# A change to a kernel

A Trainium2 kernel in raw Bass. Each change is traced through the code before it is run; then its result is given, and at the end why.

## The kernel

This version passes the check below. Parts that the changes do not touch are left out, as marked.

~~~python
from contextlib import ExitStack
import concourse.bass as bass
from concourse import mybir
f32, bf16, i32, i16 = mybir.dt.float32, mybir.dt.bfloat16, mybir.dt.int32, mybir.dt.int16
ALU = mybir.AluOpType
ACT = mybir.ActivationFunctionType
AX = mybir.AxisListType
ENG = mybir.EngineType
P = 128
CH = 16
GR = 4
TABLES = 8
# ... lines 13 to 15 left out
def gnn_kernel(nc, x, src, dst, ea, ew, w0, b0, g0, be0, wq, bq, wk, bk, wv, bv, we, wskip, bskip,
               g1, be1, w2, b2, w3, wself, out):
    N, F = x.shape
    E = src.shape[0]
    ED = ea.shape[1]
    assert F == P
    W = (N + P - 1) // P
    NP = W * P
    T = (E + P - 1) // P
    PB = (T + W - 1 + P - 1) // P
    PC = PB * P
# ... lines 27 to 29 left out
    FX = F + X1
# ... lines 31 to 34 left out
    REST = N - FULL * P
    BLK = [(b, min(4, W - b)) for b in range(0, W, 4)]
    NB = len(BLK)
# ... lines 38 to 40 left out
    FW = N // 2
    FP = T + FW - 1
    NBK = (FP + 63) // 64
    FB = NBK // 2
    assert FB * P == FP and FP == NBK * 64
    FA = (FW + P - 1) // P
    J = 2 * W
    HB = 16
    AK = W + 2
    def dram(name, shape, dt):
        return nc.dram_tensor(name, shape, dt).ap()
    W1 = W + 1
    ROWS = P * W1
    def by_partition(t):
        return t.rearrange("(p w) f -> p w f", p=P)
    src_t, dst_all = dram("src_tiles", [PC, P], i32), dram("dst_tiles", [PC + 1, P], i32)
# ... lines 57 to 71 stand in the diff
            return ctx.enter_context(nc.sbuf_tensor(name, shape, dt))
        def sem(name):
            return ctx.enter_context(nc.semaphore(name))
        X = sb("X", [P, W, F])
        NH = max(W * F, CH * FX + CH * P + 13 * P + GR * P // 2)
        NR1 = max((3 * W * FX + 1) // 2, 5 * CH * P, 4 * PC, FB * 2 * P, (3 * W * P + 1) // 2, 2 * TABLES * 4 * P)
# ... lines 78 to 94 stand in the diff
        iota = sb("iota", [P, P])
        row = sb("row", [P, 1])
        ident = sb("ident", [P, P])
# ... lines 98 to 100 left out
        zeros = sb("zeros", [P, P])
# ... lines 102 to 109 left out
        C = sb("C", [P, FX])
        VX = sb("VX", [P, X1])
        VXT = sb("VXT", [X1, P])
# ... lines 113 to 119 stand in the diff
        rows_ea = HT[:, 0:2 * P * ED].rearrange("p (u a) -> p u a", u=2)
        rows_srcf = pairs(HT[:, 2 * P * ED:2 * P * ED + PC])
        prep = sb("prep", [P, 4 * PB + 3 * (W - 1)])
        last, pair, wof, negw = (prep[:, i * PB:(i + 1) * PB] for i in range(4))
# ... lines 124 to 136 left out
        at = P + 5
        attr_s = R2[:, at:at + CH * ED].rearrange("p (c a) -> p c a", a=ED)
        at += CH * ED
        place_s, src_s, dst_s = (R2[:, at + k * CH:at + (k + 1) * CH].bitcast(i32) for k in range(3))
# ... lines 141 to 147 stand in the diff
        mcol = sb("mcol", [P, NBK])
        node0 = sb("node0", [1, NBK], i32)
        at = 0
# ... lines 151 to 157 left out
        at = (at + FA * FB + 1) // 2
# ... lines 159 to 162 left out
        part, part_i = R2[:, 6 * P:6 * P + 1], R2[:, 6 * P + 1:6 * P + 2].bitcast(i32)
# ... lines 164 to 174 left out
        cb, r1b, htb = accflat.bitcast(bf16), r1.bitcast(bf16), HT.bitcast(bf16)
        val_c, sl_c = cb[:, 0:FP], cb[:, FP:2 * FP]
# ... lines 177 to 180 left out
        nl, nw, nl_i, nw_i = (R2[:, k * NBK:(k + 1) * NBK] for k in range(4))
# ... lines 182 to 192 left out
        QT = accflat[:, 0:NP]
# ... lines 194 to 196 left out
        at = CH * FX
# ... lines 198 to 205 left out
        pick = hflat[:, at:at + GR * P // 2].bitcast(bf16)[0:3 * GR, :].rearrange("r (j n) -> r j n", j=GR)
        at += GR * P // 2
        assert at <= NH
# ... lines 209 to 229 stand in the diff
            return psum[:, b, :].rearrange("p (k f) -> p k f", f=P)
        def dep(s):
            return psum[:, s // 3, (s % 3) * FX:(s % 3 + 1) * FX]
# ... lines 233 to 253 left out
        s_frow = sem("fine_rows_gathered")
        s_fval = sem("fine_rows_are_numbers")
        s_ft = sem("fine_rows_transposed")
        s_ftv = sem("fine_values_copied")
        s_fts = sem("fine_sources_copied")
# ... lines 259 to 281 left out
        s_drow = sem("pair_rows_of_dst_gathered")
        s_rows = sem("pair_rows_gathered")
        s_srcf = sem("src_rows_are_numbers")
        s_eag = [sem("attr_rows_gathered0"), sem("attr_rows_gathered1")]
        s_eaw = [sem("attr_rows_stored0"), sem("attr_rows_stored1")]
        s_loc = sem("pair_rows_are_numbers")
# ... lines 288 to 296 stand in the diff
        s_dgr = sem("degree_roots")
        s_ln0 = sem("first_norm_done")
        s_lnc = sem("rows_centred")
        s_lnq = sem("rows_squared")
        s_lnv = sem("row_variances")
# ... lines 302 to 308 stand in the diff
        s_use = sem("rows_used")
        s_z = sem("sums_ready")
        s_tr = sem("block_transposed")
        s_trc = sem("block_copied")
# ... lines 313 to 343 left out
        s_et = sem("exponentials_transposed")
# ... lines 345 to 364 stand in the diff
        assert 0 < TAIL and 0 < REST
# ... lines 366 to 375 left out
        def load_windows(eng, first, n):
            return nc.values_load_multi_w_load_instructions(
                win[0:1, bass.ds(first, n)], engines=[eng], min_val=0, max_val=W - 1,
                skip_runtime_bounds_check_because="a count of at most W - 1 boundaries")[1]
# ... lines 380 to 390 left out
        def attention(eng, body):
# ... lines 392 to 396 left out
            for k in range(LAST, PC + LAST - 32 * TURNS, 2):
# ... lines 398 to 403 stand in the diff
                    body(i, u, *args)
        @block.sync
        def _(sp):
            sp.dma_start(dst_t.rearrange("r e -> (r e)")[0:E], dst).then_inc(s_padd, 16)
            sp.wait_ge(s_const, 1)
            for part, value in dst_fills:
                sp.dma_start(part, value).then_inc(s_padd, 16)
# ... lines 411 to 431 left out
            sp.dma_start(tile_rows[:, 0:P], dst_t).then_inc(s_pad, 16)
            sp.dma_start(tile_rows[:, P:2 * P], src_t).then_inc(s_pad, 16)
            sp.wait_ge(s_toff, 2)
            sp.dma_start(win_d.rearrange("(b p) a -> p b a", p=P), wofi[:, :].unsqueeze(2),
                         allow_slow_non_contiguous=True).then_inc(s_pw, 16)
            sp.wait_ge(s_loc, 1)
            sp.dma_start(loc_p.rearrange("(b p) e -> p b e", p=P), rows_locb).then_inc(s_pw, 16)
            sp.wait_ge(s_pw, 32)
            sp.dma_start(win[:, :], win_d.rearrange("r a -> a r")).then_inc(s_win, 16)
            for b in range(PB):
# ... lines 442 to 460 stand in the diff
            sp.dma_start(by_partition(table)[:, 0:W, :], H).then_inc(s_tab, 16)
            sp.wait_ge(s_att, 1)
            for u in range(2):
                sp.wait_ge(s_eaw[u], 16 * len(range(u, PB, 2)))
            def load_attention(i, u):
                sp.wait_ge(s_mem, i + CH * u + CH)
                rows = loc_p[bass.ds(i + CH * u, CH), :].rearrange("(a j) e -> a (j e)", a=1)
                sp.dma_start(locrow[:, u, :], rows.broadcast_to([P, CH * P])).then_inc(s_lr[u], 2 * CH)
                for h in range(0, CH, CH // 2):
                    sp.wait_ge(s_use, i + CH * u + h + CH // 2)
                    sp.dma_start(G_att[u][:, h:h + CH // 2, F + 1:FX],
                                 ea_p[bass.ds(i + CH * u + h, CH // 2), :].rearrange("j (e a) -> e j a", a=ED)
# ... lines 473 to 495 stand in the diff
            for b in range(NBK):
# ... lines 497 to 500 left out
            sp.dma_start(ACC[:, :, 0:F], agg_d[1][0:W * P, :].rearrange("(w p) f -> p w f", p=P)).then_inc(s_sum, 16)
            sp.wait_ge(s_moc, 5 * NB)
# ... lines 503 to 506 left out
        def _(pool):
# ... lines 508 to 511 left out
            with pool.If(load_flag(ENG.Pool) > 0):
# ... lines 513 to 518 left out
                with pool.Fori(0, PC - CH + 1, CH) as c:
# ... lines 520 to 526 left out
                    for j in range(CH):
                        at_place = bass.IndirectOffsetOnAxis(ap=place_s[:, j:j + 1], axis=0)
                        for k, t, a in ((0, dst_t.rearrange("r (e a) -> (r e) a", a=1), dst_s[:, j:j + 1]),
# ... lines 530 to 532 left out
                            pool.indirect_dma_start(out=t, out_offset=at_place, in_=a, in_offset=None).then_inc(s_put[k], 16)
                    for k in range(2):
                        pool.wait_ge(s_put[k], 32 * c + 32 * CH)
# ... lines 536 to 543 stand in the diff
                for b in range(PB):
                    tile = bass.IndirectOffsetOnAxis(ap=toff[:, b:b + 1], axis=0)
                    pool.indirect_dma_start(out=rows[:, b, :], out_offset=None, in_=t, in_offset=tile).then_inc(gathered, 16)
            pool.wait_ge(s_pade, ATTR_PADS)
            for b in range(PB):
# ... lines 549 to 553 left out
                pool.indirect_dma_start(out=rows_ea[:, b % 2, :], out_offset=None, in_=ea_t, in_offset=tile).then_inc(s_eag[b % 2], 16)
            def gather(i, u, rows, slots):
# ... lines 556 to 559 left out
                nc.gpsimd.tensor_copy(idx_f[:, u, :], idx_c[:, bass.ds(i + CH * u, CH)]).then_inc(s_idx, CH)
                for q in range(4):
# ... lines 562 to 565 left out
                    for j in range(4 * q, 4 * q + 4):
                        edge = bass.IndirectOffsetOnAxis(ap=idx_f[:, u, j:j + 1], axis=0)
                        pool.indirect_dma_start(out=slots[u][:, j, 0:F], out_offset=None, in_=rows,
                                                in_offset=edge).then_inc(s_g[4 * u + q], 16)
            pool.wait_ge(s_fd, 5)
# ... lines 571 to 577 stand in the diff
                pool.indirect_dma_start(out=fine_rows[:, b, :, :].rearrange("p k e -> p (k e)").bitcast(i32), out_offset=None,
                                        in_=tile_rows, in_offset=tile).then_inc(s_frow, 16)
            def add_nodes(l):
                for b in range(NBK):
                    first = pool.value_load(node0[0:1, b:b + 1], min_val=0, max_val=2 * FW - 2)
# ... lines 583 to 585 left out
                    pool.dma_start(agg_d[l][bass.ds(first, P), :], node_s[:, b % 2, :], accum_op=ALU.add).then_inc(s_pd, 16)
# ... lines 587 to 590 left out
            pool.wait_ge(s_tab, 32)
# ... lines 592 to 614 stand in the diff
            steps = [0]
            def step(ins):
                steps[0] += 1
                ins.then_inc(s_d, 1)
                v.wait_ge(s_d, steps[0])
            def tt(o, a, b, op):
                return v.tensor_tensor(o, a, b, op)
            def ts(o, a, s1, s2, op0, op1=ALU.bypass):
                return v.tensor_scalar(o, a, s1, s2, op0, op1)
            def reduce(o, a, op=ALU.add):
                return v.tensor_reduce(out=o, in_=a, op=op, axis=AX.X)
# ... lines 626 to 630 left out
            step(v.memset(zeros[:, :], 0.0))
            step(v.memset(far[:, :], FAR))
            step(v.memset(att[:, :, :], 0.0))
# ... lines 634 to 642 stand in the diff
                mean, var, dev, inv = (lns[:, k, :] for k in range(4))
                step(reduce(mean, X[:, :, :]))
                step(ts(mean, mean, 1.0 / F, None, ALU.mult))
# ... lines 646 to 776 left out
            v.wait_ge(s_drow, 16 * PB)
            step(tt(rows_loc, rows_dst.bitcast(i32), negw.unsqueeze(2).broadcast_to([P, PB, P]), ALU.add))
# ... lines 779 to 786 stand in the diff
            step(v.scalar_tensor_tensor(rows_srcf, local, float(W1), window, ALU.mult, ALU.add))
# ... lines 788 to 811 stand in the diff
                v.tensor_copy(val_c[:, 4 * g * P:(4 * g + n) * P], psum[:, g % 2, 0:n * P]).then_inc(s_ftv, 1)
            v.wait_ge(s_ftv, FG)
            v.wait_ge(s_fts, FG)
# ... lines 815 to 869 left out
            def batch_norm(l, use, gamma):
# ... lines 871 to 883 left out
                for b, (w0_, n) in enumerate(BLK):
                    v.wait_ge(s_bt, l * NB + b + 1)
                    full = n if w0_ + n < W else n - 1
                    if full:
                        o = X[:, w0_:w0_ + full, :]
                        ins = tt(o, o, bank4(4 + b % 2)[:, 0:full, :], ALU.add)
                    if full < n:
                        o = X[0:REST, FULL, :]
                        ins = tt(o, o, bank4(4 + b % 2)[0:REST, full, :], ALU.add)
                    ins.then_inc(s_btc, 1)
                v.wait_ge(s_btc, (l + 1) * NB)
            batch_norm(0, 0, cols[:, 1:2])
            layer_norm(1)
            v.sem_inc(s_h, 1)
# ... lines 898 to 904 stand in the diff
                v.wait_ge(s_qh, q + 1)
                high = Q3[:, 0, w0_:w0_ + n, :]
# ... lines 907 to 912 left out
            v.wait_ge(s_tab, 32)
            v.wait_ge(s_trc, 2 * NB)
# ... lines 915 to 989 left out
            v.wait_ge(s_acc, PC)
# ... lines 991 to 993 left out
            step(tt(ACC, ACC, den.unsqueeze(2).broadcast_to([P, W, FX]), ALU.mult))
            v.sem_inc(s_agn, 1)
# ... lines 996 to 1033 stand in the diff
                    o = X[:, w0_:w0_ + n, :]
                    tt(o, o, bank4(2 + b % 2)[:, 0:n, :], ALU.add).then_inc(s_moc, 1)
                v.wait_ge(s_moc, (use + 1) * NB)
# ... lines 1037 to 1050 left out
        def _(t):
            def mm(o, lhs_t, rhs, start=True, stop=True):
                return nc.tensor.matmul(o, lhs_t, rhs, start=start, stop=stop)
# ... lines 1054 to 1078 left out
            for a in range(FA):
                last_ins = mm(psum[:, 6, 2 * P:2 * P + FB], bnd_r[:, a, :], bnd_c[:, a, :], start=a == 0, stop=a == FA - 1)
# ... lines 1081 to 1085 left out
            for k in range(4):
                last_ins = mm(psum[:, 7, k * FB:(k + 1) * FB], spread[:, k, :], wof_f)
            last_ins.then_inc(s_hs, 1)
            PG = (PB + 3) // 4
            t.wait_ge(s_loc, 1)
            def to_columns(a, rows):
                for g in range(PG):
                    n = min(4, PB - 4 * g)
                    for j in range(n):
# ... lines 1095 to 1108 stand in the diff
                    t.wait_ge(s_ftv, g - 1)
                    t.wait_ge(s_fts, g - 1)
                for k, rows in enumerate((fine_dst, fine_src)):
                    for j in range(min(4, FB - 4 * g)):
                        last_ins = nc.tensor.transpose(bank4(2 * k + g % 2)[:, j, :], rows[:, 4 * g + j, :], ident[:, :])
                    last_ins.then_inc(s_ft, 1)
            t.wait_ge(s_fval, 2)
            for b in range(NBK):
                last_ins = mm(psum[:, 4, b:b + 1], in_pair[:, 64 * b:64 * b + 64, :].rearrange("p q d -> p (q d)"), ones_b[:, :])
            last_ins.then_inc(s_hs, 1)
            t.wait_ge(s_fval, 3)
            for b in range(NBK):
                last_ins = mm(psum[:, 5, 0:W], node_l[:, b, :], node_w[:, b, :], start=b == 0, stop=b == NBK - 1)
# ... lines 1122 to 1146 left out
            def transposes(use, view, rows=P):
                t.wait_ge(s_trc, use * NB)
                for b, (w0_, n) in enumerate(BLK):
                    if b >= 2:
                        t.wait_ge(s_trc, use * NB + b - 1)
                    for j in range(n):
                        last_ins = nc.tensor.transpose(bank4(b % 2)[0:rows, j, :], view(w0_ + j), ident[:, :])
                    last_ins.then_inc(s_tr, 1)
# ... lines 1155 to 1205 left out
            def attention_tensor(i, k):
# ... lines 1207 to 1233 left out
                if there(i, k + 2):
# ... lines 1235 to 1239 left out
                    for s in (s0, s0 + 1):
                        for part in range(3):
                            ins = mm(two(0, s, FX), member[:, s // CH, s % CH, :],
# ... lines 1243 to 1251 left out
            t.wait_ge(s_trc, 4 * NB)
            def attention_out(bank, w, n):
                nodes = slice(w * P, (w + n) * P)
                o = psum[:, bank, 0:n * P]
                mm(o, WT[:, 1, :], AGT[:, nodes], stop=False)
                mm(o, VXT[:, :], EXT[:, nodes], start=False, stop=False)
                return mm(o, WT[:, 2, :], HT[:, nodes], start=False)
            products(2, attention_out)
# ... lines 1260 to 1290 stand in the diff
                    mm(o, HT[:, (w + j) * P:(w + j + 1) * P], WT[:, 3, :], stop=False)
                    ins = mm(o, ones[0:1, :], b2row[:, :], start=False)
                return ins
            products(3, scattered_out)
            t.wait_ge(s_hsplit, 2)
            for b in range(NBK + 1):
# ... lines 1297 to 1301 left out
                if b >= 1:
                    merge(1, b - 1)
# ... lines 1304 to 1312 stand in the diff
                    mm(o, HT[:, (w + j) * P:(w + j + 1) * P], Wm[:, 5, :], stop=False)
                    ins = mm(o, H3T[:, (w + j) * P:(w + j + 1) * P], Wm[:, 6, :], start=False)
                return ins
            products(4, plain_out)
        @block.scalar
        def _(act):
            def activation(o, a, f, **kw):
                return nc.scalar.activation(o, a, f, **kw)
# ... lines 1321 to 1334 left out
            activation(WT[:, :, :], bank4(6), ACT.Copy).then_inc(s_wtc, 1)
            def layer_norm(l):
                act.wait_ge(s_lnc, l + 1)
                activation(HT[:, 0:NP], hflat[:, 0:NP], ACT.Square).then_inc(s_lnq, 1)
# ... lines 1339 to 1352 stand in the diff
                activation(sl_c[:, 4 * g * P:(4 * g + n) * P], psum[:, 2 + g % 2, 0:n * P], ACT.Copy).then_inc(s_fts, 1)
            act.wait_ge(s_dg, 1)
            activation(dinv[:, :], dinv[:, :], ACT.Sqrt).then_inc(s_dgr, 1)
            def copy_nodes(l, b):
# ... lines 1357 to 1360 left out
                activation(node_s[:, b % 2, :], psum[:, 6 + b % 2, 0:F], ACT.Copy).then_inc(s_me, 1)
            act.wait_ge(s_h, 1)
            activation(H3[:, :, 0, :], H, ACT.Copy).then_inc(s_hhi, 1)
            for b in range(NBK + 2):
                for u in range(8):
                    if b < NBK:
# ... lines 1367 to 1370 left out
                        units = psum[:, 2 * (u % 2):2 * (u % 2) + 2, :].rearrange("p b (q c) -> p (b q) c", c=P)[:, :, 0:J]
# ... lines 1372 to 1375 left out
            def copy_blocks(use, o, rows=P):
                for b, (w0_, n) in enumerate(BLK):
                    act.wait_ge(s_tr, use * NB + b + 1)
                    activation(o[:, w0_ * P:(w0_ + n) * P], psum[0:rows, b % 2, 0:n * P], ACT.Copy).then_inc(s_trc, 1)
# ... lines 1380 to 1433 left out
            copy_blocks(2, AGT)
            copy_blocks(3, EXT, rows=X1)
# ... lines 1436 to 1461 stand in the diff
        "L2_gnn_b", "L3_gnn_W", "L3_gnn_W_self"]
def kernel(**inputs):
# ... lines 1464 to 1478 left out
~~~

## The check

Each version is built for the chip and then run in the instruction-level simulator with its race detector on. The run must end, and the outputs must be finite and agree with the reference within bounds. A version can fail by a data race, a semaphore race, a deadlock, NaN or inf, wrong values, a read of memory that it has not written, or a refusal by the build. The simulator fills memory that was never written with NaN and refuses most reads of bytes that still belong to an earlier tile.

## Change 1, to the kernel above

~~~diff
--- before.py
+++ after.py
@@ -57,15 +57,13 @@
     dst_t = dst_all[0:PC, :]
     ew_t, ea_t = dram("weight_tiles", [PC, P], f32), dram("attr_tiles", [PC, P * ED], f32)
     ea_p = dram("attr_pairs", [PC, P * ED], f32)
-    src_p = dram("src_pairs", [PC, P], f32)
     loc_p = dram("local_dst_pairs", [PC, P], bf16)
     win_d = dram("window_of_pair", [PC, 1], i16)
-    ew_pc = dram("weight_columns", [P, PC], f32)
     table = dram("gather_table", [ROWS, F], f32)
     tile_rows = dram("tile_rows", [PC, 2 * P], i32)
     adj_d = dram("adjacency_blocks", [NBK, P, W * P], bf16)
+    val_d, sl_d = (dram(name, [P, FP], bf16) for name in ("pair_values", "pair_sources"))
     agg_d = [dram(f"node_sums{l}", [AK * P, F], f32) for l in range(2)]
-    sums = [dram(f"scattered_sums{k}", [ROWS, F], f32) for k in range(TABLES)]
     ctx = ExitStack()
     with ctx:
         def sb(name, shape, dt=f32):
@@ -78,17 +76,18 @@
         hflat = sb("H", [P, NH])[:, :]
         H = hflat[:, 0:W * F].rearrange("p (w f) -> p w f", f=F)
         HT = sb("HT", [P, max(NP, 2 * P * ED + PC, 2 * PC, 3 * CH * P)])[:, :]
-        accflat = sb("ACC", [P, max(W * FX, 2 * PC + FW + 1)])[:, :]
+        accflat = sb("ACC", [P, max(W * FX, 2 * PC + FW + 1, 3 * FP // 2)])[:, :]
         ACC = accflat[:, 0:W * FX].rearrange("p (w f) -> p w f", f=FX)
         r1 = sb("R1", [P, NR1])[:, :]
         R2 = sb("R2", [P, 2 * CH * P], f32)
         G = sb("G", [P, CH, FX])
-        loc_c = sb("loc_c", [P, PC])
-        idx_c = sb("idx_c", [P, PC], i32)
+        cols_pc = sb("cols_pc", [P, 2 * PC])[:, :]
+        idx_c, aux_c = cols_pc[:, 0:PC].bitcast(i32), cols_pc[:, PC:2 * PC]
+        nidx = sb("nidx", [P, NBK], i32)
+        l2 = sb("l2", [P, J * HB // 2 + 2 * P])[:, :]
         win = sb("win", [1, PC], i16)
         idx_f = sb("idx_f", [P, 2, CH], i32)
         col_f = sb("col_f", [P, 2, 3, CH])
-        aux_c = sb("aux_c", [P, PC])
         att = sb("att", [P, 5, CH])
         iota_i = sb("iota_i", [P, P], i32)
         iota_p = sb("iota_p", [P, 1], i32)
@@ -113,7 +112,7 @@
         r2b = R2[:, :].bitcast(bf16)
         def pairs(ap):
             return ap.rearrange("p (b e) -> p b e", e=P)
-        rows_src, rows_dst, rows_ew = (pairs(r1[:, k * PC:(k + 1) * PC]) for k in range(3))
+        rows_src, rows_dst = (pairs(r1[:, k * PC:(k + 1) * PC]) for k in range(2))
         rows_locb = pairs(r1[:, 3 * PC:3 * PC + PC // 2].bitcast(bf16))
         tile_dst = pairs(accflat[:, 0:PC])
         rows_loc = pairs(accflat[:, PC:2 * PC])
@@ -141,7 +140,6 @@
         ew_s = R2[:, at + 3 * CH:at + 4 * CH]
         cmp_k = R2[:, 0:K1 * PB].rearrange("p (k b) -> p k b", b=PB)
         cmp_p = R2[:, 0:K1 * PB].rearrange("p (b k) -> p b k", k=K1)
-        onehot = R2[:, :].rearrange("p (u j n) -> p u j n", u=2, j=CH)
         fine = sb("fine", [P, 3 * FB + NBK])
         toff_f, w98, wof_f = fine[:, 0:FB].bitcast(i32), fine[:, FB:2 * FB], fine[:, 2 * FB:3 * FB]
         node = fine[:, 3 * FB:3 * FB + NBK]
@@ -209,21 +207,28 @@
         winrow = R2[:, 0:PC // 2].bitcast(i16)
         qrem = R2[:, 0:6 * FX].rearrange("p (i f) -> p i f", f=FX)
         EXT = r1[0:X1, 0:NP]
-        srcrow = r1[:, 0:2 * CH * P].rearrange("p (u m) -> p u m", u=2)
-        same = r1[:, 2 * CH * P:4 * CH * P].rearrange("p (u j e) -> p u j e", u=2, j=CH)
-        cmb = r1[:, 4 * CH * P:5 * CH * P].rearrange("p (j e) -> p j e", e=P)
-        ysc = HT[:, 0:2 * CH * P].rearrange("p (u j f) -> p u j f", u=2, j=CH)
-        earlier = HT[:, 2 * CH * P:3 * CH * P].rearrange("p (j e) -> p j e", e=P)
-        blkbuf = r1[:, 0:2 * TABLES * 4 * P].rearrange("p (u k w f) -> p u k w f", u=2, k=TABLES, w=4)
+        FG = (FB + 3) // 4
+        ew_rows = [R2[:, b * P:(b + 1) * P] for b in range(2 * CH)]
+        ew_rows += [G[:, :, :].rearrange("p j f -> p (j f)")[:, b * P:(b + 1) * P] for b in range(FB - 2 * CH)]
+        BW = [o[:, 0:NP].rearrange("p (w c) -> p w c", w=W) for o in (r1, hflat)]
+        w_c = [cols_pc.bitcast(bf16)[:, 0:FP], r1b[:, 2 * NP:2 * NP + FP], cb[:, 2 * FP:3 * FP]]
+        at = NP + FP // 2
+        by_node = r1[:, at:at + 3 * 4 * P].rearrange("p (u m) -> p u m", u=3)
+        w_rem = r1[:, at:at + 2 * 4 * P].rearrange("p (u m) -> p u m", u=2)
+        assert at + 3 * 4 * P <= NR1 and FP // 2 + J * HB // 2 <= 2 * PC and 5 * J * HB <= 4 * CH * P
+        hot_s2 = G[:, :, :].rearrange("p j f -> p (j f)")[:, 0:P * HB].bitcast(bf16).rearrange("p (u g j q) -> p u g j q", u=2, g=HB // 2, j=P)
+        ramp2 = G[:, :, :].rearrange("p j f -> p (j f)")[:, P * HB:P * HB + P].bitcast(bf16).rearrange("p (j q) -> p j q", q=2)
+        pieces = [r2b[:, k * J * HB:(k + 1) * J * HB] for k in range(5)] + [cols_pc.bitcast(bf16)[:, FP:FP + J * HB]]
+        hot_w = [[o.rearrange("p (g j q) -> p g j q", g=HB // 2, j=J) for o in pieces[3 * u:3 * u + 3]] for u in range(2)]
+        hot_v2 = l2[:, 0:J * HB // 2].bitcast(bf16).rearrange("p (g j q) -> p g j q", g=HB // 2, j=J)
+        h_node = l2[:, J * HB // 2:J * HB // 2 + 2 * P].rearrange("p (u f) -> p u f", u=2)
         H3T = r1[:, 0:NP]
         AGT = hflat[:, 0:NP]
         unordered = sb("unordered", [P, 1], i32)
-        dump = sb("dump", [P, 1])
         junk = sb("junk", [P, 2, FX])
         parts = sb("parts", [P, 2, 3 * GR], bf16)
         rem_s = sb("rem_s", [P, 2, GR])
         picks = sb("picks", [P, GR])
-        lower = sb("lower", [P, P])
         psum = ctx.enter_context(nc.psum_tensor("psum", [P, 8, 512], f32))
         rows_ps = psum[0:3 * GR, 5, 2 * P:2 * P + P // 2].bitcast(bf16)
         def bank4(b):
@@ -288,9 +293,7 @@
         s_pw = sem("pair_rows_stored")
         s_win = sem("window_rows_loaded")
         s_pt = sem("pair_rows_transposed")
-        s_pta = sem("pair_columns_copied_by_scalar")
         s_ptd = sem("pair_columns_copied_by_vector")
-        s_ewp = sem("weight_columns_moved")
         s_d = sem("vector_step")
         s_deg = sem("degrees_summed")
         s_dg = sem("degrees_in_sbuf")
@@ -302,7 +305,6 @@
         s_lns = sem("row_deviations")
         s_h = sem("h_ready")
         s_tab = sem("gather_table_stored")
-        s_zero = sem("scattered_sums_zeroed")
         s_g = [sem(f"rows_gathered{k}") for k in range(8)]
         s_idx = sem("indices_placed")
         s_claim = sem("group_claimed")
@@ -345,20 +347,16 @@
         s_etc = sem("exponentials_copied")
         s_acc = sem("attention_added")
         s_agn = sem("attention_normalised")
-        s_sr = [sem("src_rows_loaded0"), sem("src_rows_loaded1")]
-        s_m2 = sem("same_and_weighted_written")
-        s_col = sem("columns_placed")
-        s_same = sem("equal_src_written")
-        s_ear = sem("earlier_edges_written")
-        s_small = sem("duplicates_step")
-        s_cm = sem("combination_ready")
-        s_cmc = sem("combination_copied")
-        s_y = sem("rows_to_scatter_ready")
-        s_yc = sem("rows_to_scatter_copied")
-        s_ix2 = sem("scatter_indices_ready")
-        s_clm2 = sem("scatter_claimed")
-        s_sc = [sem(f"scattered{k}") for k in range(TABLES)]
-        s_bl = [sem("sum_blocks_loaded0"), sem("sum_blocks_loaded1")]
+        s_vs = sem("pair_columns_moved")
+        s_hv = sem("value_one_hots_written")
+        s_wo = sem("weighted_one_hots_written")
+        s_wb = sem("weighted_adjacency_built")
+        s_we = sem("weighted_adjacency_copied")
+        s_hx = [sem("node_rows_gathered0"), sem("node_rows_gathered1")]
+        s_tt = sem("sources_turned")
+        s_te = sem("turned_sources_copied")
+        s_tm = sem("sources_multiplied")
+        s_ta = sem("sources_added")
         s_out = sem("output_stored")
         block = ctx.enter_context(nc.Block())
         TAIL = T * P - E
@@ -398,6 +396,11 @@
                 body(32 * TURNS, k)
         def two(bank, k, width):
             return psum[:, bank + k // 2 % 2, k % 2 * width:(k % 2 + 1) * width]
+        def groups_of(q):
+            b, i = q // 4, q % 4
+            if not 1 <= b <= NBK:
+                return range(0)
+            return range(NB * (b - 1) + NB * i // 4, NB * (b - 1) + NB * (i + 1) // 4)
         def loop(eng, body, n, *args, first=0):
             with eng.Fori(first, n - 2 * CH + 1, 2 * CH) as i:
                 for u in range(2):
@@ -442,19 +445,19 @@
                 sp.wait_ge(s_eag[b % 2], 16 * (b // 2 + 1))
                 sp.dma_start(ea_p[b * P:(b + 1) * P, :], rows_ea[:, b % 2, :]).then_inc(s_eaw[b % 2], 16)
             sp.wait_ge(s_srcf, 1)
-            sp.dma_start(src_p.rearrange("(b p) e -> p b e", p=P), rows_srcf).then_inc(s_pw, 16)
-            sp.wait_ge(s_pta, 2 * ((PB + 3) // 4))
-            sp.dma_start(ew_pc, aux_c[:, :]).then_inc(s_ewp, 16)
+            sp.wait_ge(s_ftv, FG)
+            sp.dma_start(val_d, val_c).then_inc(s_vs, 16)
+            sp.wait_ge(s_fts, FG)
+            sp.dma_start(sl_d, sl_c).then_inc(s_vs, 16)
             sp.wait_ge(s_h, 1)
             sp.dma_start(agg_d[0][0:W * P, :].rearrange("(w p) f -> p w f", p=P), H).then_inc(s_hinit, 16)
             for b in range(NBK):
                 sp.wait_ge(s_ev, 8 * b + 8)
                 sp.dma_start(adj_d[b], adj[:, b % 2].rearrange("p w c -> p (w c)")).then_inc(s_ast[b % 2], 16)
-                if b % 8 == 7 and b // 8 < TABLES:
-                    sp.dma_start(by_partition(sums[b // 8]), zeros[:, :].unsqueeze(1).broadcast_to([P, W1, F])).then_inc(s_zero, 16)
             sp.wait_ge(s_pd, 16 * NBK)
+            sp.wait_ge(s_vs, 32)
             sp.dma_start(ACC[:, :, 0:F], agg_d[0][0:W * P, :].rearrange("(w p) f -> p w f", p=P)).then_inc(s_sum, 16)
-            sp.wait_ge(s_pw, 48)
+            sp.wait_ge(s_pw, 32)
             sp.wait_ge(s_z, 1)
             sp.dma_start(winrow, win_d.rearrange("r a -> a r").broadcast_to([P, PC])).then_inc(s_win, 16)
             sp.wait_ge(s_h, 2)
@@ -473,23 +476,11 @@
                                  ).then_inc(s_ea[2 * u + 2 * h // CH], 2 * CH)
             loop(sp, load_attention, PC)
             sp.wait_ge(s_acc, PC)
-            sp.wait_ge(s_ewp, 16)
-            sp.dma_start(aux_c[:, :], ew_pc).then_inc(s_ewp, 16)
+            sp.wait_ge(s_trc, 4 * NB)
+            sp.dma_start(val_c, val_d).then_inc(s_vs, 16)
+            sp.dma_start(sl_c, sl_d).then_inc(s_vs, 16)
             sp.wait_ge(s_h, 3)
-            def load_src_rows(i, u):
-                sp.wait_ge(s_m2, i + CH * u + CH)
-                rows = src_p[bass.ds(i + CH * u, CH), :].rearrange("(a j) e -> a (j e)", a=1)
-                sp.dma_start(srcrow[:, u, :], rows.broadcast_to([P, CH * P])).then_inc(s_sr[u], 2 * CH)
-            loop(sp, load_src_rows, PC)
-            for k in range(TABLES):
-                sp.wait_ge(s_sc[k], 16 * PC // TABLES)
-            sp.wait_ge(s_y, 16 + PC)
-            for b, (w0_, n) in enumerate(BLK):
-                if b >= 2:
-                    sp.wait_ge(s_tr, 4 * NB + b - 1)
-                for k in range(TABLES):
-                    sp.dma_start(blkbuf[:, b % 2, k, 0:n, :],
-                                 by_partition(sums[k])[:, w0_:w0_ + n, :]).then_inc(s_bl[b % 2], 16)
+            sp.dma_start(by_partition(table)[:, 0:W, :], H).then_inc(s_tab, 16)
             sp.wait_ge(s_h, 4)
             for u in range(2):
                 sp.wait_ge(s_ast[u], 16 * (NBK // 2))
@@ -536,8 +527,7 @@
             pool.sem_inc(s_order, 1)
             pool.wait_ge(s_toff, 1)
             pool.sem_inc(s_claim, 1)
-            for t, rows, gathered in ((dst_t, rows_dst.bitcast(i32), s_drow), (src_t, rows_src.bitcast(i32), s_rows),
-                                      (ew_t, rows_ew, s_rows)):
+            for t, rows, gathered in ((dst_t, rows_dst.bitcast(i32), s_drow), (src_t, rows_src.bitcast(i32), s_rows)):
                 if t is src_t:
                     pool.wait_ge(s_pad, PADS)
                     pool.sem_inc(s_claim, 1)
@@ -571,7 +561,6 @@
             pool.wait_ge(s_pad, PADS + 32)
             pool.wait_ge(s_srcf, 1)
             pool.wait_ge(s_pw, 32)
-            pool.wait_ge(s_pta, 2 * ((PB + 3) // 4))
             pool.sem_inc(s_claim, 1)
             for b in range(FB):
                 tile = bass.IndirectOffsetOnAxis(ap=toff_f[:, b:b + 1], axis=0)
@@ -592,23 +581,16 @@
             for u in range(2):
                 gather(0, u, table, G_att)
             loop(pool, gather, PC, table, G_att, first=2 * CH)
-            def scatter(i, u):
-                for j in range(CH):
-                    if j == 0:
-                        pool.wait_ge(s_ix2, i + CH * u + CH)
-                    if j % 4 == 0:
-                        pool.wait_ge(s_yc, i + CH * u + j + 4)
-                    if u + j // TABLES > 0 or not isinstance(i, int):
-                        pool.wait_ge(s_sc[j % TABLES], (i + CH * u) * (16 // TABLES) + 16 * (j // TABLES))
-                    pool.sem_inc(s_clm2, 1)
-                    node = bass.IndirectOffsetOnAxis(ap=idx_f[:, u, j:j + 1], axis=0)
-                    pool.indirect_dma_start(out=sums[j % TABLES], out_offset=node, in_=ysc[:, u, j, :],
-                                            in_offset=None, compute_op=ALU.add).then_inc(s_sc[j % TABLES], 16)
-            pool.sem_inc(s_clm2, 32)
-            pool.wait_ge(s_zero, 16 * TABLES)
-            for u in range(2):
-                scatter(0, u)
-            loop(pool, scatter, PC, first=2 * CH)
+            pool.wait_ge(s_acc, PC)
+            for b in range(FB):
+                tile = bass.IndirectOffsetOnAxis(ap=toff_f[:, b:b + 1], axis=0)
+                pool.indirect_dma_start(out=ew_rows[b], out_offset=None, in_=ew_t, in_offset=tile).then_inc(s_frow, 16)
+            pool.wait_ge(s_tab, 48)
+            for b in range(NBK):
+                if b >= 2:
+                    pool.wait_ge(s_tm, NB * (b - 1))
+                nodes = bass.IndirectOffsetOnAxis(ap=nidx[:, b:b + 1], axis=0)
+                pool.indirect_dma_start(out=h_node[:, b % 2, :], out_offset=None, in_=table, in_offset=nodes).then_inc(s_hx[b % 2], 16)
             add_nodes(1)
         @block.vector
         def _(v):
@@ -634,9 +616,7 @@
             step(v.memset(X[:, FULL, :], 0.0))
             step(ts(ident[:, :], iota[:, :], row[:, 0:1], None, ALU.is_equal))
             step(v.tensor_copy(ident_b[:, :], ident[:, :]))
-            step(ts(lower[:, :], iota[:, :], row[:, 0:1], None, ALU.is_lt))
             step(ts(thr, iota[:, 0:K1], 1.0, float(P), ALU.add, ALU.mult))
-            step(ts(dump[:, :], row[:, :], float(W1), float(W), ALU.mult, ALU.add))
             step(ts(pair, iota[:, 0:PB], float(P), row[:, 0:1], ALU.mult, ALU.add))
             v.sem_inc(s_const, 1)
             def layer_norm(l):
@@ -779,8 +759,7 @@
             step(v.tensor_copy(rows_locb, rows_loc))
             v.sem_inc(s_loc, 1)
             PG = (PB + 3) // 4
-            v.wait_ge(s_pta, PG)
-            v.wait_ge(s_rows, 16 * 2 * PB)
+            v.wait_ge(s_rows, 16 * PB)
             window, local = rows_src.bitcast(i32), rows_dst.bitcast(i32)
             step(ts(local, window, P - 1, None, ALU.bitwise_and))
             step(ts(window, window, P.bit_length() - 1, None, ALU.logical_shift_right))
@@ -788,24 +767,24 @@
             v.sem_inc(s_srcf, 1)
             for g in range(PG):
                 n = min(4, PB - 4 * g)
-                v.wait_ge(s_pt, PG + g + 1)
+                v.wait_ge(s_pt, g + 1)
                 v.tensor_copy(idx_c[:, 4 * g * P:(4 * g + n) * P], psum[:, g, 0:n * P]).then_inc(s_ptd, 1)
             v.wait_ge(s_frow, 16 * FB)
             for u in range(2):
                 v.wait_ge(s_eaw[u], 16 * len(range(u, PB, 2)))
-            v.wait_ge(s_pw, 48)
+            v.wait_ge(s_ptd, PG)
             step(ts(fine_sw.bitcast(i32), fine_src.bitcast(i32), P.bit_length() - 1, None, ALU.logical_shift_right))
             step(ts(fine_src.bitcast(i32), fine_src.bitcast(i32), P - 1, None, ALU.bitwise_and))
             step(v.scalar_tensor_tensor(fine_dst, fine_dst.bitcast(i32), float(W), fine_sw.bitcast(i32), ALU.mult, ALU.add))
             step(tt(fine_dst, fine_dst, w98.unsqueeze(2).broadcast_to([P, FB, P]), ALU.subtract))
             step(v.tensor_copy(fine_src, fine_src.bitcast(i32)))
             v.sem_inc(s_fval, 1)
-            FG = (FB + 3) // 4
             step(ts(nl_i.bitcast(i32), node, 1.0, None, ALU.mult))
             step(ts(nw_i.bitcast(i32), nl_i.bitcast(i32), P.bit_length() - 1, None, ALU.logical_shift_right))
             step(ts(nl_i.bitcast(i32), nl_i.bitcast(i32), P - 1, None, ALU.bitwise_and))
             step(v.tensor_copy(nl, nl_i.bitcast(i32)))
             step(v.tensor_copy(nw, nw_i.bitcast(i32)))
+            step(v.scalar_tensor_tensor(nidx[:, :], nl, float(W1), nw, ALU.mult, ALU.add))
             for g in range(FG):
                 n = min(4, FB - 4 * g)
                 v.wait_ge(s_ft, 2 * g + 1)
@@ -898,7 +877,6 @@
             v.wait_ge(s_win, 32)
             same_w = R2[:, PC // 2:PC // 2 + PC - 1]
             step(tt(same_w, winrow[:, 1:PC], winrow[:, 0:PC - 1], ALU.is_equal))
-            v.wait_ge(s_ewp, 16)
             step(ts(aux_c[:, 1:PC], same_w, -2.0 * NOTHING, NOTHING, ALU.mult, ALU.add))
             step(v.memset(aux_c[:, 0:1], NOTHING))
             for q, (w0_, n) in enumerate(QB):
@@ -996,38 +974,49 @@
             batch_norm(1, 2, cols[:, 5:6])
             layer_norm(2)
             v.sem_inc(s_h, 1)
-            v.sem_inc(s_m2, 32)
-            v.wait_ge(s_ewp, 32)
-            v.sem_inc(s_small, CH)
-            def combine_vector(i, u):
-                p0 = i + CH * u
-                idx = idx_c[:, bass.ds(p0, CH)]
-                locf, ewf, idf = (col_f[:, u, k, :] for k in range(3))
-                v.wait_ge(s_cm, p0 + CH)
-                v.tensor_copy(locf, loc_c[:, bass.ds(p0, CH)])
-                v.tensor_copy(ewf, aux_c[:, bass.ds(p0, CH)])
-                v.tensor_copy(idf, idx).then_inc(s_col, CH)
-                v.wait_ge(s_sr[u], i + 2 * CH)
-                v.wait_ge(s_col, p0 + CH)
-                tt(same[:, u], pairs(srcrow[:, u, :]), idf.unsqueeze(2).broadcast_to([P, CH, P]), ALU.is_equal).then_inc(s_same, CH)
-                for j in range(CH):
-                    v.tensor_scalar(onehot[:, u, j, :], iota[:, :], locf[:, j:j + 1], ewf[:, j:j + 1],
-                                    ALU.is_equal, ALU.mult).then_inc(s_m2, 1)
-                v.wait_ge(s_same, p0 + CH)
-                v.wait_ge(s_small, CH + 4 * p0)
-                tt(earlier, same[:, u], lower[:, :].unsqueeze(1).broadcast_to([P, CH, P]), ALU.mult).then_inc(s_ear, CH)
-                v.wait_ge(s_ear, p0 + CH)
-                reduce(dup, earlier).then_inc(s_small, CH)
-                v.wait_ge(s_small, 4 * p0 + 2 * CH)
-                ts(dup, dup, 1.0, None, ALU.min).then_inc(s_small, CH)
-                ts(tgt, idf, -1.0, dump[:, 0:1], ALU.mult, ALU.add).then_inc(s_small, CH)
-                v.wait_ge(s_small, 4 * p0 + 4 * CH)
-                tt(tgt, tgt, dup, ALU.mult).then_inc(s_small, CH)
-                v.wait_ge(s_small, 4 * p0 + 5 * CH)
-                v.wait_ge(s_clm2, p0 + 24)
-                tt(idx_f[:, u, :], tgt, idf, ALU.add).then_inc(s_ix2, CH)
-            dup, tgt = att[:, 0, :], att[:, 1, :]
-            loop(v, combine_vector, PC)
+            v.wait_ge(s_trc, 4 * NB)
+            for g in range(FG):
+                n = min(4, FB - 4 * g) * P
+                at = slice(4 * g * P, 4 * g * P + n)
+                v.wait_ge(s_fts, FG + g + 1)
+                step(tt(w_rem[:, g % 2, 0:n], psum[:, 6 + g % 2, 0:n], w_c[0][:, at], ALU.subtract))
+                v.sem_inc(s_ftv, 1)
+                step(v.tensor_copy(w_c[1][:, at], w_rem[:, g % 2, 0:n]))
+                step(tt(w_c[2][:, at], w_rem[:, g % 2, 0:n], w_c[1][:, at], ALU.subtract))
+            step(v.tensor_copy(ramp2, iota[:, :].unsqueeze(2).broadcast_to([P, P, 2])))
+            v.wait_ge(s_vs, 64)
+            def add_sources(n):
+                w0_, k = BLK[n % NB]
+                o = HT[:, w0_ * P:(w0_ + k) * P]
+                v.wait_ge(s_tm, n + 1)
+                if n < NB:
+                    v.tensor_copy(o, psum[:, 6 + n % 2, 0:k * P]).then_inc(s_ta, 1)
+                else:
+                    v.wait_ge(s_ta, n - NB + 1)
+                    tt(o, o, psum[:, 6 + n % 2, 0:k * P], ALU.add).then_inc(s_ta, 1)
+            for q in range(4 * NBK + 5):
+                u, at = q % 2, slice(q * HB, (q + 1) * HB)
+                due = list(groups_of(q - 1))
+                twos = "p (g q) -> p g q"
+                if q < 4 * NBK:
+                    if q >= 2:
+                        v.wait_ge(s_wb, 2 * q - 2)
+                    tt(hot_s2[:, u], sl_c[:, at].rearrange(twos, q=2).unsqueeze(2).broadcast_to([P, HB // 2, P, 2]),
+                       ramp2.unsqueeze(1).broadcast_to([P, HB // 2, P, 2]), ALU.is_equal)
+                    if q >= 1:
+                        v.wait_ge(s_wo, q)
+                    tt(hot_v2, val_c[:, at].rearrange(twos, q=2).unsqueeze(2).broadcast_to([P, HB // 2, J, 2]),
+                       ramp2[:, 0:J, :].unsqueeze(1).broadcast_to([P, HB // 2, J, 2]), ALU.is_equal).then_inc(s_hv, 1)
+                for n in due[0:2]:
+                    add_sources(n)
+                if q < 4 * NBK:
+                    v.wait_ge(s_hv, q + 1)
+                    for k in range(3):
+                        ins = tt(hot_w[u][k], hot_v2, w_c[k][:, at].rearrange(twos, q=2).unsqueeze(2).broadcast_to([P, HB // 2, J, 2]),
+                                 ALU.mult)
+                    ins.then_inc(s_wo, 1)
+                for n in due[2:]:
+                    add_sources(n)
             def add_blocks(use):
                 for b, (w0_, n) in enumerate(BLK):
                     v.wait_ge(s_mo, use * NB + b + 1)
@@ -1095,14 +1084,9 @@
                         last_ins = nc.tensor.transpose(bank4(g)[:, j, :], rows[:, 4 * g + j, :], ident[:, :])
                     last_ins.then_inc(s_pt, 1)
             assert PG <= 4
-            to_columns(0, rows_loc)
-            t.wait_ge(s_pta, PG)
             t.wait_ge(s_srcf, 1)
-            to_columns(1, rows_srcf)
+            to_columns(0, rows_srcf)
             t.wait_ge(s_ptd, PG)
-            t.wait_ge(s_rows, 16 * 2 * PB)
-            to_columns(2, rows_ew)
-            t.wait_ge(s_pta, 2 * PG)
             t.wait_ge(s_fval, 1)
             for g in range((FB + 3) // 4):
                 if g >= 2:
@@ -1260,31 +1244,56 @@
             transposes_back(1)
             t.wait_ge(s_h, 3)
             t.wait_ge(s_btc, 2 * NB)
-            t.sem_inc(s_cm, 32)
-            t.sem_inc(s_y, 16)
-            def combine_tensor(i, u):
-                p0 = i + CH * u
-                for q in range(4):
-                    w = load_windows(ENG.PE, p0 + 4 * q, 4)
-                    t.wait_ge(s_m2, 32 + p0 + 4 * q + 4)
-                    t.wait_ge(s_cmc, p0 + 4 * q + 4)
-                    for j in range(4 * q, 4 * q + 4):
-                        mm(bank4(q)[:, j % 4, :], onehot[:, u, j, :], same[:, u, j, :]).then_inc(s_cm, 1)
-                    t.wait_ge(s_cmc, 16 + p0 + 4 * q + 4)
-                    for j in range(4 * q, 4 * q + 4):
-                        mm(bank4(4 + q)[:, j % 4, :], cmb[:, j, :],
-                           H[:, bass.ds(w[j - 4 * q], 1), :].rearrange("p a f -> p (a f)")).then_inc(s_y, 1)
-            loop(t, combine_tensor, PC)
-            t.wait_ge(s_trc, 4 * NB)
-            for b, (w0_, n) in enumerate(BLK):
-                t.wait_ge(s_bl[b % 2], 16 * TABLES * (b // 2 + 1))
-                if b >= 2:
-                    t.wait_ge(s_trc, 4 * NB + b - 1)
-                for j in range(n):
-                    for k in range(TABLES):
-                        last_ins = mm(bank4(b % 2)[:, j, :], blkbuf[:, b % 2, k, j, :], ident[:, :], start=k == 0, stop=k == TABLES - 1)
-                last_ins.then_inc(s_tr, 1)
-            t.wait_ge(s_trc, 5 * NB)
+            t.wait_ge(s_frow, 32 * FB)
+            for g in range(FG):
+                if g >= 2:
+                    t.wait_ge(s_ftv, FG + g - 1)
+                for j in range(min(4, FB - 4 * g)):
+                    last_ins = nc.tensor.transpose(bank4(6 + g % 2)[:, j, :], ew_rows[4 * g + j], ident[:, :])
+                last_ins.then_inc(s_ft, 1)
+            def build_weighted(n):
+                if n % 2 == 0:
+                    t.wait_ge(s_wo, n // 2 + 1)
+                if n >= 2:
+                    t.wait_ge(s_we, n - 1)
+                u = n // 2 % 2
+                for k in range(8):
+                    q = 8 * (n % 2) + k
+                    for part in range(3):
+                        last_ins = mm(psum[:, 2 * (n % 2) + k // 4, k % 4 * P:k % 4 * P + J], hot_s2[:, u, q // 2, :, q % 2],
+                                      hot_w[u][part][:, q // 2, :, q % 2], start=part == 0, stop=part == 2)
+                last_ins.then_inc(s_wb, 1)
+            def turn(n):
+                w0_, k = BLK[n % NB]
+                b = n // NB
+                if n % NB == 0:
+                    t.wait_ge(s_we, 8 * b + 8)
+                if n >= 2:
+                    t.wait_ge(s_te, n - 1)
+                for j in range(k):
+                    last_ins = nc.tensor.transpose(bank4(4 + n % 2)[:, j, :], BW[b % 2][:, w0_ + j, :], ident[:, :])
+                last_ins.then_inc(s_tt, 1)
+            def send(n):
+                w0_, k = BLK[n % NB]
+                b = n // NB
+                if n % NB == 0:
+                    t.wait_ge(s_hx[b % 2], 16 * (b // 2 + 1))
+                t.wait_ge(s_te, n + 1)
+                if n >= 2:
+                    t.wait_ge(s_ta, n - 1)
+                mm(psum[:, 6 + n % 2, 0:k * P], h_node[:, b % 2, :], by_node[:, n % 3, 0:k * P]).then_inc(s_tm, 1)
+            t.wait_ge(s_ftv, 2 * FG)
+            for q in range(4 * NBK + 4):
+                due = list(groups_of(q))
+                for h in range(2):
+                    if q < 4 * NBK:
+                        build_weighted(2 * q + h)
+                    for n in due[2 * h:2 * h + 2]:
+                        turn(n)
+                        if n > 0:
+                            send(n - 1)
+            send(NB * NBK - 1)
+            t.wait_ge(s_ta, NB * NBK)
             def scattered_out(bank, w, n):
                 for j in range(n):
                     o = bank4(bank)[:, j, :]
@@ -1304,9 +1313,9 @@
                 if b < NBK:
                     aggregate(1, b, adj3[b % 3], range(28, W))
             t.wait_ge(s_z, 2)
-            transposes(5, lambda w: ACC[:, w, 0:F])
-            transposes(6, lambda w: H[:, w, :])
-            t.wait_ge(s_trc, 7 * NB)
+            transposes(4, lambda w: ACC[:, w, 0:F])
+            transposes(5, lambda w: H[:, w, :])
+            t.wait_ge(s_trc, 6 * NB)
             def plain_out(bank, w, n):
                 for j in range(n):
                     o = bank4(bank)[:, j, :]
@@ -1339,14 +1348,6 @@
                 act.wait_ge(s_lnv, l + 1)
                 activation(lns[:, 2, :], lns[:, 1, :], ACT.Sqrt).then_inc(s_lns, 1)
             layer_norm(0)
-            PG = (PB + 3) // 4
-            def copy_columns(a, o):
-                for g in range(PG):
-                    n = min(4, PB - 4 * g)
-                    act.wait_ge(s_pt, a * PG + g + 1)
-                    activation(o[:, 4 * g * P:(4 * g + n) * P], psum[:, g, 0:n * P], ACT.Copy).then_inc(s_pta, 1)
-            copy_columns(0, loc_c[:, :])
-            copy_columns(2, aux_c[:, :])
             for g in range((FB + 3) // 4):
                 n = min(4, FB - 4 * g)
                 act.wait_ge(s_ft, 2 * g + 2)
@@ -1436,26 +1437,40 @@
             use_products(2, HT, ACT.Relu, cols[:, 4:5])
             batch_norm(1, ACT.Identity, cols[:, 6:7], AGT)
             layer_norm(2)
+            for g in range(FG):
+                n = min(4, FB - 4 * g)
+                act.wait_ge(s_ft, 2 * FG + g + 1)
+                activation(w_c[0][:, 4 * g * P:(4 * g + n) * P], psum[:, 6 + g % 2, 0:n * P], ACT.Copy).then_inc(s_fts, 1)
             act.wait_ge(s_h, 3)
-            act.sem_inc(s_cmc, 16)
-            def combine_scalar(i, u):
-                p0 = i + CH * u
-                for q in range(4):
-                    act.wait_ge(s_cm, 32 + p0 + 4 * q + 4)
-                    act.wait_ge(s_y, p0 + 4 * q + 4)
-                    activation(cmb[:, 4 * q:4 * q + 4, :], bank4(q), ACT.Copy).then_inc(s_cmc, 4)
-                    act.wait_ge(s_y, 16 + p0 + 4 * q + 4)
-                    act.wait_ge(s_clm2, p0 + 4 * q + 12)
-                    activation(ysc[:, u, 4 * q:4 * q + 4, :], bank4(4 + q), ACT.Copy).then_inc(s_yc, 4)
-            loop(act, combine_scalar, PC)
-            copy_blocks(4, HT)
+            act.wait_ge(s_tab, 48)
+            def copy_weighted(n):
+                act.wait_ge(s_wb, n + 1)
+                b, u = n // 8, n % 8
+                if u == 0 and b >= 2:
+                    act.wait_ge(s_tt, NB * (b - 1))
+                units = psum[:, 2 * (n % 2):2 * (n % 2) + 2, :].rearrange("p b (q c) -> p (b q) c", c=P)[:, :, 0:J]
+                activation(BW[b % 2][:, :, 16 * u:16 * u + 16].rearrange("p w (q d) -> p w q d", d=2),
+                           units.rearrange("p q (d w) -> p w q d", d=2), ACT.Copy).then_inc(s_we, 1)
+            def copy_turned(n):
+                k = BLK[n % NB][1]
+                act.wait_ge(s_tt, n + 1)
+                if n >= 3:
+                    act.wait_ge(s_tm, n - 2)
+                activation(by_node[:, n % 3, 0:k * P], psum[:, 4 + n % 2, 0:k * P], ACT.Copy).then_inc(s_te, 1)
+            for q in range(4 * NBK + 4):
+                due = list(groups_of(q))
+                for h in range(2):
+                    if q < 4 * NBK:
+                        copy_weighted(2 * q + h)
+                    for n in due[2 * h:2 * h + 2]:
+                        copy_turned(n)
             layer_norm(3)
             act.wait_ge(s_h, 4)
             activation(H3[:, :, 0, :], H, ACT.Copy).then_inc(s_hhi, 1)
             for b in range(NBK):
                 copy_nodes(1, b)
-            copy_blocks(5, HT)
-            copy_blocks(6, H3T)
+            copy_blocks(4, HT)
+            copy_blocks(5, H3T)
 _INS = ["x", "src", "dst", "edge_attr_10", "edge_weight", "L0_gnn_weight", "L0_gnn_bias", "L0_gnn_gamma",
         "L0_gnn_beta", "L1_gnn_Wq", "L1_gnn_bq", "L1_gnn_Wk", "L1_gnn_bk", "L1_gnn_Wv", "L1_gnn_bv",
         "L1_gnn_We", "L1_gnn_Wskip", "L1_gnn_bskip", "L1_gnn_gamma", "L1_gnn_beta", "L2_gnn_W",
~~~

### Trace

1. Hunks in order.
- DRAM: `src_p`, `ew_pc`, `sums` go; `val_d`, `sl_d` [P, FP] bf16 come.
- SBUF: `accflat` at least `3*FP//2`; `loc_c`, `idx_c`, `aux_c` become `cols_pc` [P, 2*PC]; new `nidx`, `l2`.
- `rows_ew`, `onehot` go.
- New views `ew_rows` (R2, G), `BW` (r1, hflat), `w_c`, `by_node`, `w_rem`, `hot_s2`, `ramp2`, `hot_w`, `hot_v2`, `h_node`; a new assert.
- Three semaphore hunks: `s_pta`, `s_ewp`, `s_zero` go.
- The scatter semaphores give way to `s_vs`, `s_hv`, `s_wo`, `s_wb`, `s_we`, `s_hx`, `s_tt`, `s_te`, `s_tm`, `s_ta`.
- `groups_of(q)`.
- Sync: stores `val_c`, `sl_c`; `s_pw` wait 48 to 32; later reloads them and stores `H` to `table`.
- Pool: no `ew_t` gather early; no `s_pta` wait; the scatter becomes gathers of `ew_rows`, `h_node`.
- Vector: constants dropped; prep waits changed; `nidx`; `s_ewp` wait dropped; new weight split, one-hots, `add_sources`.
- Tensor: one `to_columns`; new `build_weighted`, `turn`, `send`; transposes renumbered 4, 5.
- Scalar: `copy_columns` goes; `copy_weighted`, `copy_turned`; `copy_blocks` renumbered.

2. Sizes. N and E are not printed. `w98`, FP = 128·FB = 64·NBK and `len(groups_of)` at most 4 fit W = 98, J = 196 only if J fits a slot. It does not: `psum[..., k % 4 * P:k % 4 * P + J]` and the unchanged `c=P)[:, :, 0:J]` need J ≤ 128, so W ≤ 64. `range(28, W)` gives W > 28. So W = 49, J = 98 (`w98`), NB = 13 is the consistent reading, and `groups_of` gives 3, 3, 3, 4 groups per block. R2 holds 8192 bf16; five pieces take 5·98·16 = 7840. G holds 16·FX ≥ 2200 floats; `hot_s2` and `ramp2` take 2048+128 = 2176. These fit. Space falls overall: `loc_c` and `lower` go, `l2` adds 1040 floats.

3. Prep counts. `s_pw`: two sync increments remain, 32; the `src_p` store is gone, so 32 is the total. `s_rows`: only `src_t`, 16·PB. `s_pt`: one `to_columns`, PG increments, vector waits `g + 1`. `s_ptd` reaches PG, which tensor and vector await. `s_trc`: uses 0 to 3, then 4 and 5, total 6·NB, matching `t.wait_ge(s_trc, 6 * NB)`. The counts agree.

4. Removed waits in prep. `v.wait_ge(s_pta, PG)` ordered the tensor read of `rows_loc`; that read is gone. `rows_loc` is now read only by the stepped `tensor_copy(rows_locb, rows_loc)`. The overwrite of `rows_dst` by `local` follows its stepped read. `t.wait_ge(s_ptd, PG)` frees banks 0 to 3 before the fine transposes. The `s_pw` 48 wait protected `rows_srcf` in HT from `fine_sw`; the remaining reader is tensor, and `v.wait_ge(s_ptd, PG)` implies its transposes finished. Did it also cover `rows_locb` in r1? `pool.wait_ge(s_pw, 32)` precedes the `fine_rows` gather, which vector awaits through `s_frow`. Closed.

5. `val_c`, `sl_c` stores read `accflat`. The first printed overwrite is `sp.dma_start(ACC[:, :, 0:F], agg_d[0]...)`, after `sp.wait_ge(s_vs, 32)`. The DMA reads race only with other reads. The reload follows `s_acc` PC and `s_trc` 4·NB, when blocks 2 and 3 of ACC are transposed and copied. `w_c[2]` in `accflat` is written after vector's own `s_trc` 4·NB wait. `s_vs` is awaited only at 32 and 64, both full sums, and the reloads follow the wait at 32.

6. `ew_rows` gather. It writes R2 and G after `pool.wait_ge(s_acc, PC)`. `s_frow` stood at 16·FB, awaited long before; tensor waits 32·FB. Does anything use R2 or G between attention and this stage, such as `batch_norm(1, ...)` scratch? Those lines are left out. The printed part of `batch_norm` uses X, banks 4 and 5, and AGT.

7. Weight split. Tensor transposes group g into bank 6+g%2 and increments `s_ft` once, from 2·FG. Scalar waits 2·FG+g+1, copies to `w_c[0]`, increments `s_fts`. Vector waits `s_fts` FG+g+1, so scalar's PSUM read is complete before vector's; the Trainium skill, "PSUM — Partial Sum Buffer", says two readers on one bank collide, and this wait separates them. Tensor g=2 waits `s_ftv` FG+1, given after vector's step on g=0. `w_c[0]` overwrites `idx_c`, last read by Pool in attention; the transposes follow Pool's gather. `w_rem`, `w_c[1]` lie in r1 at floats NP onward, past EXT (0:NP). `ramp2` in G sits at float 2048; `ew_rows` in G is read by transposes complete by vector's last `s_fts` wait. The same covers `hot_w` in R2 and `hot_s2`.

8. One-hot pipeline. q=0: no wait, `hot_s2[:,0]`, `hot_v2`, `s_hv`=1, three products, `s_wo`=1. `hot_s2` has no increment, but the later vector instruction's `s_wo` completion follows it on a FIFO queue. q=2 rewrites u=0 after `s_wb` ≥ 2, builds 0 and 1. q≥1 rewrites `hot_v2` after `s_wo` ≥ q. `build_weighted(n)` uses banks 0,1 or 2,3, waits `s_we` n−1. Each column slot runs its three parts consecutively, so a later `start` clears only bits of finished groups.

9. `BW`. `BW[0]` is r1[0:NP], written after `s_wb` ≥ 1, after `products(2)` read EXT on tensor. `BW[1]` overwrites H: scalar waits `s_tab` 48, and `s_tab` was 32 before the new store. Is H read after the loop? `scattered_out` prints HT with `WT[:, 3, :]` and the bias only; `layer_norm(3)` rebuilds H. Eight copies write columns 16u to 16u+16, all 128. `copy_weighted` for b=2 waits `s_tt` NB; block 0's turns run at q=4..7, and n=16 is q=8. Satisfied.

10. Deadlock test. Tensor q=4: build 8, turn 0 (`s_we` 8), turn 1, send 0 (`s_te` 1; scalar does copy_weighted 8, copy_turned 0). Then build 9, turn 2, send 1. q=5: build 10 needs `s_wo` 6; vector q=5 first does add_sources 0, 1, needing `s_tm` 2, given in q=4. Turn 3, send 2 waits `s_ta` 1; vector then adds 2. With four groups at q=7 (9..12): sends 8..11; vector q=8 adds 9, 10 first, needing `s_tm` 11, reached. `s_wb` 2q−2 is met. Last: groups end at q=4·NBK+3, final `send`, vector's q=4·NBK+4 adds them; `s_ta` reaches NB·NBK. No cycle.

11. Slots. `by_node` n%3: copy n waits `s_tm` n−2, send n−3 done. Banks 4,5: turn waits `s_te` n−1. Banks 6,7: send waits `s_ta` n−1; first use follows `s_ftv` 2·FG. `by_node` overlaps `w_rem`, finished before `s_wo` 1. `h_node`: gather b waits `s_tm` NB(b−1), one semaphore per slot. HT accumulation waits `s_ta` n−NB+1; its first write follows tensor's `products(2)` read.

12. Values. `nidx` = local·W1 + window matches `by_partition(table)`. Could a node index reach window W, a row that the store of `H` does not write? `node` is formed in lines left out; `max_val=2 * FW - 2` plus 127 can pass NP, and column W of `table` is written, if at all, in unseen lines. The `s_tab` count of 32 before attention shows two stores, one not printed. The weights travel as three bf16 parts, near fp32 accuracy.

13. Weighing. No printed wait is short and no cycle appears. The open risks are scratch use of R2 or G beside the `ew_rows` gather, and the padding rows of `table`; both rest on unseen lines. The riskiest printed access is `copy_weighted` into `BW[1]` over H, closed by `act.wait_ge(s_tab, 48)`. A pass is the forecast, with a data race the next most likely result.

Verdict before the run: it passes the check (chance of passing: 57 in 100).

### Result

The version passed the check. It also gave the right result on a Trainium2 chip.

## Why change 1 passed

A near version failed with a data race:

~~~text
RaceCondition: Single-core race (core 0)
WRITE(l2) without proper synchronization with prior op READ(l2) which is DVE instruction #12139, but this WRITE is only synchronized with DVE instructions through #12136.
Prior Instruction I-7468 : DVE TensorTensor out=[dt.bfloat16@R2_set+3136:[[8192, 128], [1, 1568]]] in=[dt.bfloat16@l2_set:[[2080, 128], [1, 1568]], dt.bfloat16@ACC_set+9472:[[14208, 128], [2, 8], [0, 98], [1, 2]]] op=AluOpType.mult  update:S[weighted_one_hots_written]++1
[cut]
~~~

From that version to this one:

~~~diff
--- before.py
+++ after.py
@@ -1004,4 +1004,6 @@
                     tt(hot_s2[:, u], sl_c[:, at].rearrange(twos, q=2).unsqueeze(2).broadcast_to([P, HB // 2, P, 2]),
                        ramp2.unsqueeze(1).broadcast_to([P, HB // 2, P, 2]), ALU.is_equal)
+                    if q >= 1:
+                        v.wait_ge(s_wo, q)
                     tt(hot_v2, val_c[:, at].rearrange(twos, q=2).unsqueeze(2).broadcast_to([P, HB // 2, J, 2]),
                        ramp2[:, 0:J, :].unsqueeze(1).broadcast_to([P, HB // 2, J, 2]), ALU.is_equal).then_inc(s_hv, 1)
~~~

The tight spot is `hot_v2`, a single slot in `l2` that VectorE rewrites on every trip with q < 4·NBK and reads in three products. `v.wait_ge(s_wo, q)` holds the rewrite until trip q−1's last product has completed. The `s_wb` wait cannot do this: it is absent at q=1, and `2 * q - 2` implies only `s_wo` ≥ q−1.

The near version lacks that line. Its message names I-7468, which writes `R2_set+3136` (2·1568, `hot_w[0][2]`), reads `l2` and `ACC_set+9472`, and increments `s_wo`. The row of 14208 is 3·FP, so FP = 4736 and 9472 = 2·FP: `w_c[2]` at q=0. The racing write is cut off; it is likely `hot_v2` at q=1. #12136 is likely the q=0 write awaited through `s_hv`, leaving the three products up to #12139 uncovered.

The rule comes from the message: on VectorE a write after an earlier instruction's read needs a wait or an explicit drain, even on one engine. The Trainium skill, "VectorE: DVE Perf Modes", is narrower: it measures stale read-after-write and says one intervening op removes it. It does not cover write-after-read, and the `hot_s2` op intervenes here. The near version on a chip: not run.

The trace in hindsight. The forecast was right. One clause of step 2 is false: W = 98 would give NB = 25 and groups of 6, 6, 6 and 7, so groups of at most 4 do not fit it, whatever the slot width; its conclusion, W = 49, stands. Step 8 closed the decisive place: "q≥1 rewrites `hot_v2` after `s_wo` ≥ q". Step 13 ranked `BW[1]` as riskiest and did not single this out. Step 2 inferred J = 98; the message confirms it (`[0, 98]`, 1568, `l2` row 2080 = 2·1040). Its size for G rested on the unprinted X1. Step 4 (`fine_sw` in HT), step 9 (`layer_norm(3)` rebuilding H) and steps 6 and 12 rested on left-out lines. The pass settles the R2 and G scratch doubt and the `table` padding doubt for these inputs.

To carry over. Where a raw Bass loop rewrites a single-slot buffer that the same engine read on the previous trip, look for a wait on the last reader's increment before the rewrite. Count whether nearby cross-engine waits reach trip q−1 or only q−2.
